# Expert stage: input turns carried across loop trips with one extra fetch per layer, and the half-residual update split in two

A Trainium2 kernel in raw Bass, reviewed for correctness before it was run.

## The reference

~~~python
import numpy as np
import jax
import jax.numpy as jnp
def _softmax(x, axis=-1):
    return jax.nn.softmax(x, axis=axis)
def _gelu(x):
    return jax.nn.gelu(x, approximate=True)
def _silu(x):
    return jax.nn.silu(x)
def _sigmoid(x):
    return jax.nn.sigmoid(x)
def _layernorm(x, axis=-1, eps=1e-05):
    m = jnp.mean(x, axis=axis, keepdims=True)
    v = jnp.var(x, axis=axis, keepdims=True)
    return (x - m) / jnp.sqrt(v + eps)
def _scatter_add(tgt, idx, src, axis=0):
    return tgt.at[idx].add(src)
def _segment_sum(src, seg, n):
    return jax.ops.segment_sum(src, seg, n)
kernel_name = 'mk_macaron_d1_jaxref_r8_df00b2'
def setup_inputs(seed: int=0):
    np.random.seed(seed)
    _w = jnp.asarray
    def _L0_attn_setup():
        import jax, jax.numpy as jnp
        import numpy as np
        D_MODEL = 128
        key = jax.random.key(seed)
        k1, k2, k3, k4 = jax.random.split(key, 4)
        B, T, D, E = (8, 256, 128, 128)
        x = jax.random.normal(k1, (B, T, D), dtype=jnp.float32)
        Wq = jax.random.normal(k2, (D, E), dtype=jnp.float32) * (1.0 / np.sqrt(D))
        Wk = jax.random.normal(k3, (D, E), dtype=jnp.float32) * (1.0 / np.sqrt(D))
        Wv = jax.random.normal(k4, (D, E), dtype=jnp.float32) * (1.0 / np.sqrt(D))
        return {'x': x, 'Wq': Wq, 'Wk': Wk, 'Wv': Wv}
    _L0_attn_in = _L0_attn_setup()
    def _L0_ffn_setup():
        import jax, jax.numpy as jnp
        import numpy as np
        B, S, H, NH, E, F = (4, 128, 128, 16, 8, 512)
        D = H // NH
        EPS = 1e-05
        def _layernorm(x, g, b):
            mu = jnp.mean(x, axis=-1, keepdims=True)
            var = jnp.var(x, axis=-1, keepdims=True)
            return (x - mu) * jax.lax.rsqrt(var + EPS) * g + b
        key = jax.random.key(seed)
        ks = jax.random.split(key, 16)
        s = 0.02
        return {'x': jax.random.normal(ks[0], (B, S, H), jnp.float32), 'ln1_g': jnp.ones((H,), jnp.float32), 'ln1_b': jnp.zeros((H,), jnp.float32), 'ln2_g': jnp.ones((H,), jnp.float32), 'ln2_b': jnp.zeros((H,), jnp.float32), 'wq': jax.random.normal(ks[1], (H, H), jnp.float32) * s, 'bq': jnp.zeros((H,), jnp.float32), 'wk': jax.random.normal(ks[2], (H, H), jnp.float32) * s, 'bk': jnp.zeros((H,), jnp.float32), 'wv': jax.random.normal(ks[3], (H, H), jnp.float32) * s, 'bv': jnp.zeros((H,), jnp.float32), 'wo': jax.random.normal(ks[4], (H, H), jnp.float32) * s, 'bo': jnp.zeros((H,), jnp.float32), 'gate_w': jax.random.normal(ks[5], (H, E), jnp.float32) * s, 'gate_b': jnp.zeros((E,), jnp.float32), 'w1': jax.random.normal(ks[6], (E, H, F), jnp.float32) * s, 'b1': jnp.zeros((E, F), jnp.float32), 'w2': jax.random.normal(ks[7], (E, F, H), jnp.float32) * s, 'b2': jnp.zeros((E, H), jnp.float32)}
    _L0_ffn_in = _L0_ffn_setup()
    _d = {'L0_attn_x': _L0_attn_in['x'], 'L0_attn_Wq': _L0_attn_in['Wq'], 'L0_attn_Wk': _L0_attn_in['Wk'], 'L0_attn_Wv': _L0_attn_in['Wv'], 'L0_ffn_ln1_g': _L0_ffn_in['ln1_g'], 'L0_ffn_ln1_b': _L0_ffn_in['ln1_b'], 'L0_ffn_ln2_g': _L0_ffn_in['ln2_g'], 'L0_ffn_ln2_b': _L0_ffn_in['ln2_b'], 'L0_ffn_wq': _L0_ffn_in['wq'], 'L0_ffn_bq': _L0_ffn_in['bq'], 'L0_ffn_wk': _L0_ffn_in['wk'], 'L0_ffn_bk': _L0_ffn_in['bk'], 'L0_ffn_wv': _L0_ffn_in['wv'], 'L0_ffn_bv': _L0_ffn_in['bv'], 'L0_ffn_wo': _L0_ffn_in['wo'], 'L0_ffn_bo': _L0_ffn_in['bo'], 'L0_ffn_gate_w': _L0_ffn_in['gate_w'], 'L0_ffn_gate_b': _L0_ffn_in['gate_b'], 'L0_ffn_w1': _L0_ffn_in['w1'], 'L0_ffn_b1': _L0_ffn_in['b1'], 'L0_ffn_w2': _L0_ffn_in['w2'], 'L0_ffn_b2': _L0_ffn_in['b2']}
    _x0 = _d['L0_attn_x']
    _d['L0_attn_x'] = jax.random.normal(jax.random.fold_in(jax.random.key(seed), 1), (4, 512, 128), dtype=_x0.dtype)
    del _x0
    return _d
def reference(L0_attn_x, L0_attn_Wq, L0_attn_Wk, L0_attn_Wv, L0_ffn_ln1_g, L0_ffn_ln1_b, L0_ffn_ln2_g, L0_ffn_ln2_b, L0_ffn_wq, L0_ffn_bq, L0_ffn_wk, L0_ffn_bk, L0_ffn_wv, L0_ffn_bv, L0_ffn_wo, L0_ffn_bo, L0_ffn_gate_w, L0_ffn_gate_b, L0_ffn_w1, L0_ffn_b1, L0_ffn_w2, L0_ffn_b2):
    def _L0_attn_ref(x, Wq, Wk, Wv):
        import jax, jax.numpy as jnp
        import numpy as np
        D_MODEL = 128
        T = x.shape[1]
        Q = x @ Wq
        K = x @ Wk
        V = x @ Wv
        scale = 1.0 / jnp.sqrt(jnp.asarray(D_MODEL, dtype=x.dtype))
        w = jnp.einsum('bte,bse->bts', Q, K) * scale
        causal = jnp.tril(jnp.ones((T, T), dtype=bool))
        w = jnp.where(causal, w, -jnp.inf)
        w = jax.nn.softmax(w, axis=-1)
        return w @ V
    def _L0_ffn_ref(x, ln1_g, ln1_b, ln2_g, ln2_b, wq, bq, wk, bk, wv, bv, wo, bo, gate_w, gate_b, w1, b1, w2, b2):
        import jax, jax.numpy as jnp
        import numpy as np
        B, S, H, NH, E, F = (4, 128, 128, 16, 8, 512)
        D = H // NH
        EPS = 1e-05
        def _layernorm(x, g, b):
            mu = jnp.mean(x, axis=-1, keepdims=True)
            var = jnp.var(x, axis=-1, keepdims=True)
            return (x - mu) * jax.lax.rsqrt(var + EPS) * g + b
        b, s, h = x.shape
        hn = _layernorm(x, ln1_g, ln1_b)
        q = (hn @ wq + bq).reshape(b, s, NH, D).transpose(0, 2, 1, 3)
        k = (hn @ wk + bk).reshape(b, s, NH, D).transpose(0, 2, 1, 3)
        v = (hn @ wv + bv).reshape(b, s, NH, D).transpose(0, 2, 1, 3)
        scores = jnp.einsum('bhqd,bhkd->bhqk', q, k) / jnp.sqrt(jnp.float32(D))
        attn = jax.nn.softmax(scores, axis=-1)
        o = jnp.einsum('bhqk,bhkd->bhqd', attn, v)
        o = o.transpose(0, 2, 1, 3).reshape(b, s, h)
        x = x + (o @ wo + bo)
        hn2 = _layernorm(x, ln2_g, ln2_b).reshape(-1, h)
        logits = hn2 @ gate_w + gate_b
        idx = jnp.argmax(logits, axis=-1)
        mid = jax.nn.relu(jnp.einsum('th,ehf->etf', hn2, w1) + b1[:, None, :])
        y = jnp.einsum('etf,efh->eth', mid, w2) + b2[:, None, :]
        moe = y[idx, jnp.arange(hn2.shape[0])]
        return x + moe.reshape(b, s, h)
    x = L0_attn_x
    x = x + 0.5 * _L0_ffn_ref(_layernorm(x, axis=-1), L0_ffn_ln1_g, L0_ffn_ln1_b, L0_ffn_ln2_g, L0_ffn_ln2_b, L0_ffn_wq, L0_ffn_bq, L0_ffn_wk, L0_ffn_bk, L0_ffn_wv, L0_ffn_bv, L0_ffn_wo, L0_ffn_bo, L0_ffn_gate_w, L0_ffn_gate_b, L0_ffn_w1, L0_ffn_b1, L0_ffn_w2, L0_ffn_b2)
    x = x + _L0_attn_ref(_layernorm(x, axis=-1), L0_attn_Wq, L0_attn_Wk, L0_attn_Wv)
    x = x + 0.5 * _L0_ffn_ref(_layernorm(x, axis=-1), L0_ffn_ln1_g, L0_ffn_ln1_b, L0_ffn_ln2_g, L0_ffn_ln2_b, L0_ffn_wq, L0_ffn_bq, L0_ffn_wk, L0_ffn_bk, L0_ffn_wv, L0_ffn_bv, L0_ffn_wo, L0_ffn_bo, L0_ffn_gate_w, L0_ffn_gate_b, L0_ffn_w1, L0_ffn_b1, L0_ffn_w2, L0_ffn_b2)
    return x
_drawn_inputs = setup_inputs
def setup_inputs(seed=0):
    import zlib
    import numpy as np
    out = dict(_drawn_inputs(seed))
    spreads = {'L0_ffn_ln1_g': (1.0, 0.6),
     'L0_ffn_ln1_b': (0.0, 0.8),
     'L0_ffn_ln2_g': (1.0, 0.2),
     'L0_ffn_ln2_b': (0.0, 0.403),
     'L0_ffn_bq': (0.0, 0.8),
     'L0_ffn_bk': (0.0, 0.8),
     'L0_ffn_bv': (0.0, 0.442),
     'L0_ffn_bo': (0.0, 0.1),
     'L0_ffn_gate_b': (0.0, 0.1),
     'L0_ffn_b1': (0.0, 0.45),
     'L0_ffn_b2': (0.0, 0.1)}
    factors = {'L0_ffn_wq': 8.0, 'L0_ffn_wk': 8.0, 'L0_ffn_wv': 7.476, 'L0_ffn_wo': 3.194}
    for name, (base, spread) in spreads.items():
        noise = np.random.default_rng([zlib.crc32(name.encode()), seed]).standard_normal(out[name].shape)
        drawn = base * np.exp(spread * noise) if base else spread * noise
        out[name] = jnp.asarray(drawn.astype(out[name].dtype))
    for name, factor in factors.items():
        out[name] = (out[name] * factor).astype(out[name].dtype)
    return out
~~~

## The kernel before

This version passed the check below.

Parts that the change does not touch are left out, as marked.

~~~python
from contextlib import ExitStack
import numpy as np
import concourse.bass as bass
from concourse import mybir
F32 = mybir.dt.float32
BF16 = mybir.dt.bfloat16
I32 = mybir.dt.int32
U32 = mybir.dt.uint32
ALU = mybir.AluOpType
ACT = mybir.ActivationFunctionType
AX = mybir.AxisListType
P = 128
B, T = 4, 512
TT = T // P
NT = B * TT
NH, HD = 16, 8
E, F = 8, 512
FC = F // P
EPS = 1e-5
GROUP = 4
GROUPS = NH // GROUP
PARTS = 3
Q_PART = (0, 0, 0, 1, 1, 2)
K_PART = (0, 1, 2, 0, 1, 0)
RUNS = ((0, 3), (3, 2), (5, 1))
STACK = len(Q_PART) * HD
SROWS = 2 * STACK
VW = HD + 1
TILES = NT + E - 1
TILES += TILES % 2
LDQK = 4
STORED = 2 * len(RUNS) * 16
_AT, _W = {}, 0
# ... lines 34 to 39 left out
PARAMS = _W
DEEP = 6
BEHIND = 3
EW = F + FC * P + FC + P
PREP_ORDER = (("x", 0), ("x", 1), ("u", 0), ("x", 2), ("u", 1), ("x", 3), ("u", 2), ("u", 3))
NEXT = ((0,), (1, 2), (3, 4), ())
PREPARED = sum(map(len, NEXT))
# ... lines 47 to 51 left out
class Tally:
# ... lines 53 to 60 left out
    def enter(self, i, per):
        self.base, self.per, self.start = i * per, per, self.n
    def leave(self, rounds):
        assert self.n - self.start == self.per, (self.n - self.start, self.per)
        self.n = self.start + rounds * self.per
# ... lines 66 to 95 left out
LATE = (6, 7)
TAIL = ("values", "max", "values", "max", "oT", "max", "OT", "max", "wo")
def at_end(k, u):
    return k == 2 * GROUPS - 1 and u in LATE
RING = ring_entries()
PER = len(RING)
RING_BANKS = (0, 1, 7)
PRO = 16 + 1 + 16
ORDER = list(RING)
DVE_READ = {key: sum(o[0] != "mT" for o in ORDER[:r + 1]) for key, r in RING.items()}
DPER = PER - 2 * GROUPS
DPRO = PRO - 1
def program(nc, x, params, experts, out):
    with ExitStack() as ctx:
        def sb(name, shape, dt=F32):
            return ctx.enter_context(nc.sbuf_tensor(name, shape, dt))
        def sem(name):
            return ctx.enter_context(nc.semaphore(name))
        q_dram = nc.dram_tensor("q_stacks", (B, NH, STACK, T), BF16).ap()
        k_dram = nc.dram_tensor("k_stacks", (B, NH, STACK, T), BF16).ap()
        n_dram = nc.dram_tensor("expert_in", (NT * P, P), F32).ap()
        y_dram = nc.dram_tensor("expert_out", ((NT + TILES) * P, P), F32).ap()
        par = sb("par", [P, PARAMS])
        X = sb("X", [P, NT, P])
        U = sb("U", [P, NT, P])
        N = sb("N", [P, NT, P])
        Nb = sb("Nb", [P, 2, TT, P])
        Y = sb("Y", [P, NT, P])
# ... lines 124 to 135 left out
        M = sb("M", [P, 2, TT, GROUP])
# ... lines 137 to 139 left out
        MT = sb("MT", [PARTS * GROUP, 2, T], BF16)
# ... lines 141 to 143 left out
        O = sb("O", [P, TT, P])
        OT = sb("OT", [P, T])
# ... lines 146 to 152 left out
        L = sb("L", [P, NT, E])
# ... lines 154 to 175 left out
        W = [flat[:, i * EW:(i + 1) * EW] for i in range(DEEP)]
# ... lines 177 to 182 left out
        PS = ctx.enter_context(nc.psum_tensor("PS", [P, 8, T], F32))
        def pr(name, rows=P):
            a, b = _AT[name]
            return par[0:rows, a:b]
        S = {n: sem(n) for n in (
# ... lines 188 to 207 left out
        def _(sp):
# ... lines 209 to 219 left out
            def load_stacks(i, b):
# ... lines 221 to 224 left out
                sp.dma_start(Vs[i][:, :, :, :].rearrange("p c h w -> p (c h w)"),
                             Vall[:, bass.ds(b, 1), :].rearrange("p o w -> p (o w)")).then_inc(S[f"v_loaded{i}"], 16)
            def load_max(n, buf, i, h0):
                sp.wait_ge(S["maxT_ready"], n)
# ... lines 229 to 231 left out
            def load_weights(j, i, through=None):
                e = sp.value_load(owni[0:1, bass.ds(j, 1)], min_val=0, max_val=E - 1)
                if through is not None:
                    sp.wait_ge(S["y_ready"], through)
                sp.dma_start(W[i], experts[bass.ds(e, 1), :, :].rearrange("o p w -> p (o w)")).then_inc(S[f"w_loaded{i}"], 16)
            for layer in range(2):
                for b in range(B):
                    n = layer * B + b
                    for part in range(PARTS):
                        for j, dst in ((0, q_dram), (1, k_dram)):
# ... lines 242 to 247 left out
                            src = parts[:, b % 2, j, Q_PART[g]:Q_PART[g] + 1, :].to_broadcast([P, count, T]) if j == 0 else \
                                parts[:, b % 2, j, 0:count, :]
                            sp.dma_start(to, src).then_inc(S[f"parts_stored{b % 2}"], 16)
                    if b == 0:
                        sp.wait_ge(S["parts_stored0"], STORED * (2 * layer + 1))
# ... lines 253 to 281 left out
                for i in range(DEEP):
                    load_weights(i, i)
                rounds = TILES // DEEP
                with sp.Fori(0, rounds - 1) as it:
                    for i in range(DEEP):
                        load_weights(it * DEEP + (DEEP + i), i, it * DEEP + (2 + layer * TILES + i + 1))
                for i in range(DEEP):
                    sp.wait_ge(S[f"y_stored{i}"], 16 * rounds * (layer + 1))
                for b in range(B):
                    sp.dma_start(Y[:, b * TT:(b + 1) * TT, :],
                                 y_dram[b * T:(b + 1) * T, :].rearrange("(t p) d -> p t d", p=P)).then_inc(S[f"y_loaded{b}"], 16)
            for b in range(B):
                sp.wait_ge(S["ffn_done"], B + b + 1)
                sp.dma_start(out[b * T:(b + 1) * T, :].rearrange("(t p) d -> p t d", p=P),
                             X[:, b * TT:(b + 1) * TT, :]).then_inc(S["x_stored"], 16)
            sp.wait_ge(S["x_stored"], 16 * B)
        @block.gpsimd
        def _(pool):
            step = Tally(S["pool_step"])
            link(pool, step, nc.gpsimd.memset(nhalf[:, :], -0.5))
            link(pool, step, nc.gpsimd.memset(zero[:, :, :], 0.0))
            nc.gpsimd.memset(Qs[0][:, :, :].bitcast(F32), 0.0).then_inc(S["q_clear"], 1)
            def inverse_deviations(layer, rows, b, shifted=False):
                t = slice(b * TT, (b + 1) * TT)
                n = stat_number(layer, rows, b)
                pool.wait_ge(S["stat_done"], n)
                if shifted:
                    step.add(nc.gpsimd.tensor_scalar(shift[:, t], mv[:, t, 0], -1.0, None, ALU.mult))
                link(pool, step, nc.gpsimd.tensor_scalar(rstd[:, t, 0], mv[:, t, 1], EPS, 1.0, ALU.add, ALU.mult))
                power = nc.gpsimd.tensor_tensor(rstd[:, t, 0], rstd[:, t, 0], nhalf[:, t], ALU.pow)
                if shifted:
                    link(pool, step, power)
                    power = nc.gpsimd.tensor_tensor(shift[:, t], shift[:, t], rstd[:, t, 0], ALU.mult)
                power.then_inc(S["rstd_ready"], 1)
            def last_part(layer, b):
                n = layer * B + b
                pool.wait_ge(S["mids_ready"], 2 * n + 2)
                nc.gpsimd.tensor_tensor(parts[:, b % 2, 1, 2, :], rest[:, b % 2, 1, :], parts[:, b % 2, 1, 1, :],
                                        ALU.subtract).then_inc(S["k_parts"], 1)
            def split_max(buf, ring_read):
                m, part = M[:, buf, :, :], Mp[:, buf, :, :, :]
                pool.wait_ge(S["ring_read"], ring_read)
                link(pool, step, nc.gpsimd.tensor_tensor(part[:, :, 0, :], m, zero[:, :, :], ALU.add))
                link(pool, step, nc.gpsimd.tensor_tensor(Mr[:, :, :], m, part[:, :, 0, :], ALU.subtract))
                link(pool, step, nc.gpsimd.tensor_tensor(part[:, :, 1, :], Mr[:, :, :], zero[:, :, :], ALU.add))
                nc.gpsimd.tensor_tensor(part[:, :, 2, :], Mr[:, :, :], part[:, :, 1, :], ALU.subtract).then_inc(S["max_split"], 1)
            def freed(layer, j):
                pool.wait_ge(S[f"y_stored{j % DEEP}"], 16 * (TILES // DEEP * layer + j // DEEP + 1))
                pool.sem_inc(S["yt_free"], 1)
            for layer in range(2):
                for rows, b in PREP_ORDER:
                    inverse_deviations(layer, rows, b, shifted=(rows == "u"))
                for b in range(B - 1):
                    last_part(layer, b)
                read0 = layer * (DPRO + 2 * DPER)
                split_max(0, read0 + 16)
                last_part(layer, B - 1)
                if layer == 0:
                    nc.gpsimd.memset(Qs[1][:, :, :].bitcast(F32), 0.0).then_inc(S["q_clear"], 1)
                with pool.Fori(0, 2) as it:
                    step.enter(it, 2 * GROUPS * 3)
                    for k in range(2 * GROUPS):
                        n_read = DVE_READ[("max",) + lookahead(k - 1, 7, 1)] if k else 0
                        split_max((k + 1) % 2, it * DPER + (read0 + DPRO + n_read))
                step.leave(2)
                for b in range(B):
                    inverse_deviations(layer, "ffn", b)
                pool.wait_ge(S["tokens_ready"], layer + 1)
                pool.wait_ge(S["n_stored"], 16 * B * (layer + 1))
                def fetch(j):
                    nc.gpsimd.indirect_dma_start(xt[:, j % DEEP, :], None, n_dram,
                                                 bass.IndirectOffsetOnAxis(tok_in[:, j:j + 1], 0)).then_inc(S[f"xt_loaded{j % DEEP}"], 16)
                for j in range(DEEP):
                    fetch(j)
                for j in range(TILES):
                    if j + DEEP < TILES:
                        pool.wait_ge(S["xt_full"], layer * TILES + j + 1)
                        fetch(j + DEEP)
                    pool.wait_ge(S["y_ready"], 2 + layer * TILES + j + 1)
                    nc.gpsimd.indirect_dma_start(y_dram, bass.IndirectOffsetOnAxis(tok_out[:, j:j + 1], 0),
                                                 yt[:, j % DEEP, :], None).then_inc(S[f"y_stored{j % DEEP}"], 16)
                    if j >= BEHIND:
                        freed(layer, j - BEHIND)
                for j in range(TILES - BEHIND, TILES):
                    freed(layer, j)
                if layer == 0:
                    for b in range(B):
                        inverse_deviations(layer, "attn", b)
        @block.tensor
        def _(pe):
            ident = pr("ident")
            mm = nc.tensor.matmul
            pe.wait_ge(S["loaded"], 16)
            pe.wait_ge(S["setup_done"], 1)
            def stage_prep(layer):
                for b in range(B):
                    n = layer * B + b
                    pe.wait_ge(S["rows_ready"], n + 1)
                    for c in range(TT):
                        last = nc.tensor.transpose(PS[:, 2, c * P:(c + 1) * P], Nb[:, b % 2, c, :], ident)
                    last.then_inc(S["hT_filled"], 1)
                    pe.wait_ge(S["hT_ready"], n + 1)
                    if b:
                        pe.wait_ge(S["rests_ready"], 2 * n)
                    for j, w in enumerate(("wq", "wk")):
                        mm(PS[:, 3 + j, :], pr(w), hT[:, b % 2, :], start=True, stop=True).then_inc(S["qkv_filled"], 1)
                    if b:
                        pe.wait_ge(S["v_read"], n)
                    for c in range(TT):
                        last = mm(PS[:, 5, c * P:(c + 1) * P], hT[:, b % 2, c * P:(c + 1) * P], pr("wv"), start=True, stop=True)
                    last.then_inc(S["qkv_filled"], 1)
                first_maxima(layer)
                second_maxima(layer)
            def max_scores(slot_, i, h, c):
                return mm(PS[:, slot_, :], Qs[i][0:SROWS, h, c * P:(c + 1) * P], Ks[i][0:SROWS, h // 2, :],
                          start=True, stop=True)
            def max_columns(slot_, buf):
                bank = PS[0:PARTS * GROUP, slot_, :].bitcast(BF16)
                for c in range(TT):
                    last = nc.tensor.transpose(bank[:, c * P:(c + 1) * P],
                                               Mp[:, buf, c, :, :].rearrange("p a j -> p (a j)"), identb[:, :])
                return last
            def first_maxima(layer):
                read0 = layer * (DPRO + 2 * DPER)
# ... lines 406 to 410 left out
            def second_maxima(layer):
# ... lines 412 to 415 left out
                for e in range(16):
                    if e == 2:
                        pe.wait_ge(S["maxT_ready"], splits + 1)
                    else:
                        pe.wait_ge(S["ring_read"], read0 + 15 + e if e < 2 else read0 + 14 + e)
                    max_scores(ring_bank(17 + e), 0, GROUP + e // TT, e % TT).then_inc(S["ring_full"], 1)
            def stage_heads(layer):
# ... lines 423 to 429 left out
                with pe.Fori(0, 2) as it:
                    def fill(key):
                        r = RING[key]
                        before = ORDER[r - 3]
                        if r >= 3 and before[0] == "mT":
                            pe.wait_ge(S["maxT_ready"], it * (2 * GROUPS) + (splits + 1 + before[1]))
                        else:
                            n = DVE_READ[before] if r >= 3 else 0
                            pe.wait_ge(S["ring_read"], it * DPER + (read0 + DPRO + n))
                        return ring_bank(PRO + r)
                    def max_pass(k, h, c):
                        kk = k % (2 * GROUPS)
# ... lines 442 to 453 left out
                    def head_rows(k):
                        s = fill(("oT", k))
                        pe.wait_ge(S["o_read"], it * (2 * GROUPS) + (layer * 4 * GROUPS + k + 1))
                        for c in range(TT):
                            last = nc.tensor.transpose(PS[:, s, c * P:(c + 1) * P], oS[:, k % 2, c * P:(c + 1) * P], ident)
                        last.then_inc(S["ring_full"], 1)
                    def outputs_T(i):
                        s = fill(("OT", i))
                        pe.wait_ge(S["ring_read"], it * DPER + (read0 + DPRO + DVE_READ["oT", GROUPS * (i + 1) - 1]))
                        for c in range(TT):
                            last = nc.tensor.transpose(PS[:, s, c * P:(c + 1) * P], O[:, c, :], ident)
                        last.then_inc(S["ring_full"], 1)
                    def project(i):
                        s = fill(("wo", i))
                        pe.wait_ge(S["ring_read"], it * DPER + (read0 + DPRO + DVE_READ["OT", i]))
                        for c in range(TT):
                            last = mm(PS[:, s, c * P:(c + 1) * P], OT[:, c * P:(c + 1) * P], pr("wo"), start=True, stop=True)
                        last.then_inc(S["ring_full"], 1)
                    for k in range(2 * GROUPS):
# ... lines 473 to 508 left out
                    for what in TAIL:
# ... lines 510 to 515 left out
                        elif what == "OT":
                            outputs_T(1)
                        else:
                            project(1)
            def logits(layer, b):
                pe.wait_ge(S["hT2_ready"], layer * B + b + 1)
                if b >= 2:
                    pe.wait_ge(S["logits_read"], layer * B + b - 1)
                for c in range(TT):
                    last = mm(PS[:, 4 + b % 2, c * E:(c + 1) * E], hT2[:, b, c * P:(c + 1) * P], pr("gate_w"), start=True, stop=True)
                last.then_inc(S["logits_full"], 1)
            def stage_routing(layer):
                for b in range(B):
                    pe.wait_ge(S["n_ready"], layer * B + b + 1)
                    for c in range(TT):
                        last = nc.tensor.transpose(PS[:, b, c * P:(c + 1) * P], N[:, b * TT + c, :], ident)
                    last.then_inc(S["hT2_filled"], 1)
                    if b:
                        logits(layer, b - 1)
                logits(layer, B - 1)
                pe.wait_ge(S["hot_ready"], layer + 1)
                flat = hot[:, :, :].rearrange("p t e -> p (t e)")
                mm(PS[:, 7, 0:P], pr("before"), flat, start=True, stop=True)
                mm(PS[:, 7, P:2 * P], pr("ones"), flat, start=True, stop=True).then_inc(S["ranks_full"], 1)
                for b in range(B):
                    pe.wait_ge(S["places_ready"], layer * B + b + 1)
                    for t in range(b * TT, (b + 1) * TT):
                        last = mm(PS[:, 6, 0:2 * TILES], atPlace[:, t, :], inTile[:, t, :, :].rearrange("p a j -> p (a j)"),
                                  start=(t == 0), stop=(t == NT - 1))
                last.then_inc(S["tokens_full"], 1)
            def stage_experts(layer):
                done, rounds = layer * TILES, TILES // DEEP
                with pe.Fori(0, rounds) as it:
                    def turn(i):
                        pe.wait_ge(S[f"xt_loaded{i}"], it * 16 + (layer * rounds * 16 + 16))
                        nc.tensor.transpose(PS[:, i % 2, 0:P], xt[:, i, :], ident).then_inc(S["xt_full"], 1)
                    def result(i):
                        pe.wait_ge(S["y_ready"], it * DEEP + (done + i + 1))
                        pe.wait_ge(S["mid_ready"], it * DEEP + (done + i + 1))
                        for c in range(FC):
                            last = mm(PS[:, 4 + i % 2, 0:P], mid[i % 2][:, c, :], W[i][:, F + c * P:F + (c + 1) * P],
                                      start=(c == 0), stop=(c == FC - 1))
                        last.then_inc(S["y_full"], 1)
                    turn(0)
                    for i in range(DEEP):
                        if i < DEEP - 1:
                            turn(i + 1)
                        pe.wait_ge(S[f"w_loaded{i}"], it * 16 + (layer * rounds * 16 + 16))
                        pe.wait_ge(S["xT_ready"], it * DEEP + (done + i + 1))
                        for c in range(FC):
                            last = mm(PS[:, 2 + i % 2, c * P:(c + 1) * P], W[i][:, c * P:(c + 1) * P], xT[i % 2][:, :],
                                      start=True, stop=True)
                        last.then_inc(S["mid_full"], 1)
                        if i:
                            result(i - 1)
                    result(DEEP - 1)
            def stage_attention():
                def front(b, c):
                    hb = hT[:, b % 2, :]
                    if c == 0:
                        pe.wait_ge(S["a_rows"], b + 1)
                        if b:
                            pe.wait_ge(S["a_v_read"], b)
                        for t in range(TT):
                            last = nc.tensor.transpose(PS[:, 0, t * P:(t + 1) * P], Nb[:, b % 2, t, :], ident)
                        last.then_inc(S["a_hT_filled"], 1)
                    elif c < 3:
                        pe.wait_ge(S["a_hT_ready"], b + 1)
                        if b:
                            pe.wait_ge(S["a_qk_read"], 2 * (b - 1) + c)
                        mm(PS[:, c, :], pr("aq" if c == 1 else "ak"), hb, start=True, stop=True).then_inc(S["a_qkv_full"], 1)
                    else:
                        for t in range(TT):
                            last = mm(PS[:, 0, t * P:(t + 1) * P], hb[:, t * P:(t + 1) * P], pr("av"), start=True, stop=True)
                        last.then_inc(S["a_qkv_full"], 1)
                def scores(b, c):
                    w, n = (c + 1) * P, b * TT + c
                    if c == 0:
                        pe.wait_ge(S["a_qk_read"], 2 * (b + 1))
# ... lines 595 to 598 left out
                def turned_read(b, c):
                    if c == TT - 1:
                        pe.wait_ge(S["a_pT3_read"], b + 1)
                    else:
                        pe.wait_ge(S["a_pT_read"], (TT - 1) * b + c + 1)
                def turn(b, c):
                    pe.wait_ge(S["a_exp"], b * TT + c + 1)
                    if b * TT + c >= 2:
                        turned_read((b * TT + c - 2) // TT, (c - 2) % TT)
                    for kc in range(c + 1):
                        last = nc.tensor.transpose(PS[:, 5 + c % 2, kc * P:(kc + 1) * P], AT_p[b % 2][:, c, kc * P:(kc + 1) * P], ident)
                    last.then_inc(S["a_pT_full"], 1)
                def sums(b, c):
# ... lines 612 to 623 left out
                for s in range(B + 1):
                    for c in range(TT):
                        if s < B:
                            scores(s, c)
                        if s:
                            turn(s - 1, c)
                        if s < B - 1:
                            front(s + 1, c)
# ... lines 632 to 641 left out
        def _(act):
            activation = nc.scalar.activation
            act.wait_ge(S["loaded"], 16)
            activation(amx[:, 0, 0:1], pr("row"), ACT.Exp, scale=-1.0)
            act.wait_ge(S["setup_done"], 1)
            def stage_prep(layer):
                def rows(b):
# ... lines 649 to 654 left out
                    last.then_inc(S["rows_ready"], 1)
                def turned(b):
                    act.wait_ge(S["hT_filled"], layer * B + b + 1)
                    activation(hT[:, b % 2, :], PS[:, 2, :], ACT.Identity, bias=pr("b1"), scale=pr("g1")).then_inc(S["hT_ready"], 1)
                def firsts(b):
                    n = layer * B + b
                    if n >= 2:
                        act.wait_ge(S[f"parts_stored{b % 2}"], n // 2 * STORED)
                    for j, bias in ((0, "bq"), (1, "bk")):
                        act.wait_ge(S["qkv_filled"], 3 * n + 1 + j)
                        activation(parts[:, b % 2, j, 0, :], PS[:, 3 + j, :], ACT.Identity, bias=pr(bias)).then_inc(S["firsts_ready"], 1)
                def mids(b):
                    for j in range(2):
# ... lines 668 to 706 left out
            def stage_routing(layer):
                for b in range(B):
                    act.wait_ge(S["hT2_filled"], layer * B + b + 1)
                    activation(hT2[:, b, :], PS[:, b, :], ACT.Identity, bias=pr("b2"), scale=pr("g2")).then_inc(S["hT2_ready"], 1)
            def stage_experts(layer):
                with act.Fori(0, TILES // DEEP) as it:
# ... lines 713 to 755 left out
        def _(dve):
# ... lines 757 to 761 left out
            def setup():
                dve.wait_ge(S["loaded"], 16)
                link(dve, step, v.tensor_copy(identb[:, :], pr("ident")))
                for name, n in (("pv_done", 2), ("exp_done", 2), ("y_ready", 2),
                                ("yt_free", DEEP), ("setup_done", 1)):
                    dve.sem_inc(S[name], n)
            def statistics(layer, rows, b, src):
                for t in range(b * TT, (b + 1) * TT):
                    step.add(v.bn_stats(stats[:, t, :], src[:, t, :]))
# ... lines 771 to 773 left out
                last.then_inc(S["stat_done"], 1)
            def normalise(layer, rows, b, dst, src):
                dve.wait_ge(S["rstd_ready"], stat_number(layer, rows, b))
                for c in range(TT):
# ... lines 778 to 829 left out
            def stage_heads(layer):
                start = layer * (PRO + 2 * PER)
                read0 = layer * (DPRO + 2 * DPER)
                with dve.Fori(0, 2) as it:
# ... lines 834 to 839 left out
                    def normalise_heads(k):
# ... lines 841 to 844 left out
                        v.tensor_tensor(O[:, :, h0:h0 + GROUP * HD].rearrange("p c (j d) -> p c j d", d=HD),
                                        bank[:, :, :, 0:HD], rden[:, :, :, :].to_broadcast([P, TT, GROUP, HD]),
                                        ALU.mult).then_inc(S["ring_read"], 1)
                    def outputs_T(i):
                        s = filled(("OT", i))
# ... lines 850 to 880 left out
            def stage_routing(layer):
# ... lines 882 to 884 left out
                def choose(b):
                    t = slice(b * TT, (b + 1) * TT)
                    gb = pr("gate_b").unsqueeze(1).to_broadcast([P, TT, E])
                    io = pr("iota").unsqueeze(1).to_broadcast([P, TT, E])
                    dve.wait_ge(S["logits_full"], layer * B + b + 1)
                    link(dve, step, v.tensor_tensor(L[:, t, :], PS[:, 4 + b % 2, 0:TT * E].rearrange("p (t e) -> p t e", e=E), gb, ALU.add))
                    dve.sem_inc(S["logits_read"], 1)
                    link(dve, step, v.tensor_reduce(mx[:, t, 0], L[:, t, :], AX.X, ALU.max))
                    link(dve, step, v.tensor_tensor(L2[:, t, :], L[:, t, :], mx[:, t, :].to_broadcast([P, TT, E]), ALU.is_equal))
                    link(dve, step, v.tensor_tensor(L[:, t, :], L2[:, t, :], io, ALU.mult))
                    link(dve, step, v.tensor_reduce(mx[:, t, 0], L[:, t, :], AX.X, ALU.min))
                    return v.tensor_tensor(hot[:, t, :], io, mx[:, t, :].to_broadcast([P, TT, E]), ALU.is_equal)
                statistics(layer, "ffn", 0, U)
                for b in range(B):
# ... lines 899 to 907 left out
                link(dve, step, v.tensor_copy(cumA[:, :, :], tot))
                src, dst, d = cumA, cumB, 1
                while d < NT:
                    step.add(v.tensor_copy(dst[:, 0:d, :], src[:, 0:d, :]))
                    link(dve, step, v.tensor_tensor(dst[:, d:NT, :], src[:, d:NT, :], src[:, 0:NT - d, :], ALU.add))
                    src, dst, d = dst, src, 2 * d
                link(dve, step, v.tensor_scalar(nt[:, :], src[:, NT - 1, :], float(P - 1), 1.0 / P, ALU.add, ALU.mult))
                link(dve, step, v.tensor_scalar(nti[:, :], nt[:, :], -0.498, None, ALU.add))
                link(dve, step, v.tensor_copy(nt[:, :], nti[:, :]))
# ... lines 917 to 922 left out
                link(dve, step, v.tensor_tensor(nt[:, :], ends[:, a, :], nt[:, :], ALU.subtract))
                link(dve, step, v.tensor_scalar(nt[:, :], nt[:, :], float(P), None, ALU.mult))
                link(dve, step, v.tensor_tensor(src[:, :, :], src[:, :, :], tot, ALU.subtract))
                link(dve, step, v.tensor_tensor(src[:, :, :], src[:, :, :], rank, ALU.add))
                link(dve, step, v.tensor_tensor(src[:, :, :], src[:, :, :], nt[:, :].unsqueeze(1).to_broadcast([P, NT, E]), ALU.add))
                link(dve, step, v.tensor_tensor(src[:, :, :], src[:, :, :], hot[:, :, :], ALU.mult))
                link(dve, step, v.tensor_reduce(slotf[:, :], src[:, :, :], AX.X, ALU.add))
                link(dve, step, v.tensor_scalar(tilei[:, :], slotf[:, :], 1.0 / P, -0.498, ALU.mult, ALU.add))
                link(dve, step, v.tensor_copy(tilef[:, :, 0], tilei[:, :]))
                step.add(v.scalar_tensor_tensor(placef[:, :, 0], tilef[:, :, 0], -float(P), slotf[:, :], ALU.mult, ALU.add))
                link(dve, step, v.tensor_tensor(isTile[:, :, :], pr("tile").unsqueeze(1).to_broadcast([P, NT, TILES]),
                                                tilef[:, :, :].to_broadcast([P, NT, TILES]), ALU.is_equal))
                v.tensor_tensor(inTile[:, :, 0, :], isTile[:, :, :], pr("back").unsqueeze(2).to_broadcast([P, NT, TILES]), ALU.mult)
                v.tensor_scalar(inTile[:, :, 1, :], isTile[:, :, :], pr("row"), None, ALU.mult)
                for b in range(B):
                    t = slice(b * TT, (b + 1) * TT)
                    v.tensor_tensor(atPlace[:, t, :], pr("place").unsqueeze(1).to_broadcast([P, TT, P]),
                                    placef[:, t, :].to_broadcast([P, TT, P]), ALU.is_equal).then_inc(S["places_ready"], 1)
                link(dve, step, v.tensor_tensor(owner[:, :, :], pr("tile").unsqueeze(2).to_broadcast([P, TILES, E]),
                                                ends[:, a, :].unsqueeze(1).to_broadcast([P, TILES, E]), ALU.is_ge))
                link(dve, step, v.tensor_reduce(ownf[:, :], owner[:, :, :], AX.X, ALU.add))
                v.tensor_scalar(owni[:, :], ownf[:, :], float(E - 1), None, ALU.min).then_inc(S["owners_ready"], 1)
                dve.wait_ge(S["tokens_full"], layer + 1)
                dve.wait_ge(S["owners_ready"], layer + 1)
                link(dve, step, v.tensor_scalar(toks[:, :], PS[:, 6, 0:TILES], float(P), float(NT * P), ALU.mult, ALU.add))
                link(dve, step, v.tensor_tensor(toks[:, :], toks[:, :], PS[:, 6, TILES:2 * TILES], ALU.add))
                step.add(v.tensor_scalar(tok_in[:, :], toks[:, :], float(NT * P - 1), None, ALU.min))
                link(dve, step, v.scalar_tensor_tensor(ownf[:, :], toks[:, :], float(NT * P), pr("slot"), ALU.is_equal, ALU.mult))
                v.tensor_tensor(tok_out[:, :], toks[:, :], ownf[:, :], ALU.add).then_inc(S["tokens_ready"], 1)
            def stage_experts(layer):
                done, rounds = layer * TILES, TILES // DEEP
                with dve.Fori(0, rounds) as it:
                    def turned(i):
                        dve.wait_ge(S["xt_full"], it * DEEP + (done + i + 1))
                        v.tensor_scalar(xT[i % 2][:, :], PS[:, i % 2, 0:P], pr("g2"), pr("b2"), ALU.mult, ALU.add).then_inc(S["xT_ready"], 1)
                    def result(i):
                        dve.wait_ge(S["yt_free"], it * DEEP + (done + i + 1))
                        dve.wait_ge(S["y_full"], it * DEEP + (done + i + 1))
                        v.tensor_tensor(yt[:, i, :], PS[:, 4 + i % 2, 0:P], W[i][:, 2 * F + FC:EW], ALU.add).then_inc(S["y_ready"], 1)
                    turned(0)
                    for i in range(DEEP):
                        if i < DEEP - 1:
                            turned(i + 1)
                        if i:
                            result(i - 1)
                    result(DEEP - 1)
            def finish_ffn(layer, b):
                dve.wait_ge(S[f"y_loaded{b}"], 16 * (layer + 1))
                t = slice(b * TT, (b + 1) * TT)
                link(dve, step, v.tensor_tensor(U[:, t, :], U[:, t, :], Y[:, t, :], ALU.add))
                v.scalar_tensor_tensor(X[:, t, :].rearrange("p t d -> p (t d)"), U[:, t, :].rearrange("p t d -> p (t d)"), 0.5,
                                       X[:, t, :].rearrange("p t d -> p (t d)"), ALU.mult, ALU.add).then_inc(S["ffn_done"], 1)
            def stage_attention():
                def updated(b):
                    finish_ffn(0, b)
                    dve.wait_ge(S["ffn_done"], b + 1)
                    statistics(0, "attn", b, X)
                def rows(b):
                    if b >= 2:
                        dve.wait_ge(S["a_hT_filled"], b - 1)
                    normalise(0, "attn", b, Nb[:, b % 2, :, :], X).then_inc(S["a_rows"], 1)
                def maxima(b, c):
                    w = (c + 1) * P
                    dve.wait_ge(S["a_s_full"], b * TT + c + 1)
                    bank = PS[:, 3 + c % 2, :]
                    link(dve, step, v.tensor_tensor(bank[:, w - P:w], bank[:, w - P:w], pr("causal"), ALU.add))
                    v.tensor_reduce(amx[:, b % 2, c:c + 1], bank[:, 0:w], AX.X, ALU.max, negate=True).then_inc(S["a_max"], 1)
                def turned(b, c):
                    w = (c + 1) * P
                    dve.wait_ge(S["a_pT_full"], b * TT + c + 1)
                    v.tensor_copy(AT_pT[c % 2][:, 0:w], PS[:, 5 + c % 2, 0:w]).then_inc(S["a_pT_read"], 1)
                def add_up(b):
                    dve.wait_ge(S["a_o_full"], b + 1)
                    t = slice(b * TT, (b + 1) * TT)
                    link(dve, step, v.reciprocal(arec[:, :, 0], asum[:, b % 2, :]))
                    v.tensor_tensor(tmp[:, :, :], PS[:, 7, :].rearrange("p (c d) -> p c d", d=P),
                                    arec[:, :, :].to_broadcast([P, TT, P]), ALU.mult).then_inc(S["a_o_read"], 1)
                    dve.wait_ge(S["a_o_read"], b + 1)
                    link(dve, step, v.tensor_tensor(X[:, t, :], X[:, t, :], tmp[:, :, :], ALU.add))
                updated(0)
                updated(1)
                rows(0)
# ... lines 1005 to 1007 left out
                for s in range(B + 1):
                    for c in range(TT):
                        if s < B:
                            maxima(s, c)
                        if s and c < TT - 1:
                            turned(s - 1, c)
                    if s < 2:
                        rows(s + 2)
# ... lines 1016 to 1028 left out
def kernel(**inputs):
# ... lines 1030 to 1037 left out
    for n in ("bv", "bo", "gate_b"):
        cols[n] = np.broadcast_to(a["ffn_" + n][None, :], cols[n].shape)
    for n, m in (("g1", "ln1_g"), ("b1", "ln1_b"), ("g2", "ln2_g"), ("b2", "ln2_b"), ("bq", "bq"), ("bk", "bk")):
        cols[n] = a["ffn_" + m][:, None]
    i, j = np.arange(P)[:, None], np.arange(P)[None, :]
    cols["ident"] = (i == j).astype(np.float32)
    cols["before"] = (i < j).astype(np.float32)
    cols["ones"] = np.ones((P, P), np.float32)
# ... lines 1046 to 1061 left out
    aps = [nc.dram_tensor(n, v.shape, F32, kind="ExternalInput").ap() for n, v in arrays.items()]
    out = nc.dram_tensor("out", (B * T, P), F32, kind="ExternalOutput").ap()
    program(nc, *aps, out)
    r = run(nc, [arrays], core_ids=[0])
    return r.results[0]["out"].reshape(B, T, P)
~~~

## The change

The expert loop used to start each round of six tiles by transposing tile 0 of that round, which stalled the tensor and vector engines at every round boundary. The new version turns the first tile before the loop, and each trip turns the first tile of the next round during its last step. One dummy gather per layer keeps the loop body uniform, so each layer now has 25 turns. The residual is also split: `X += 0.5*U` runs before the experts, and only `X += 0.5*Y` is left for after the results come back.

~~~diff
--- before.py
+++ after.py
@@ -348,15 +348,16 @@
                     inverse_deviations(layer, "ffn", b)
                 pool.wait_ge(S["tokens_ready"], layer + 1)
                 pool.wait_ge(S["n_stored"], 16 * B * (layer + 1))
                 def fetch(j):
+                    k = j % TILES
                     nc.gpsimd.indirect_dma_start(xt[:, j % DEEP, :], None, n_dram,
-                                                 bass.IndirectOffsetOnAxis(tok_in[:, j:j + 1], 0)).then_inc(S[f"xt_loaded{j % DEEP}"], 16)
+                                                 bass.IndirectOffsetOnAxis(tok_in[:, k:k + 1], 0)).then_inc(S[f"xt_loaded{j % DEEP}"], 16)
                 for j in range(DEEP):
                     fetch(j)
                 for j in range(TILES):
-                    if j + DEEP < TILES:
-                        pool.wait_ge(S["xt_full"], layer * TILES + j + 1)
+                    if j + DEEP <= TILES:
+                        pool.wait_ge(S["xt_full"], layer * (TILES + 1) + j + 1)
                         fetch(j + DEEP)
                     pool.wait_ge(S["y_ready"], 2 + layer * TILES + j + 1)
                     nc.gpsimd.indirect_dma_start(y_dram, bass.IndirectOffsetOnAxis(tok_out[:, j:j + 1], 0),
                                                  yt[:, j % DEEP, :], None).then_inc(S[f"y_stored{j % DEEP}"], 16)
@@ -544,25 +545,28 @@
                                   start=(t == 0), stop=(t == NT - 1))
                 last.then_inc(S["tokens_full"], 1)
             def stage_experts(layer):
                 done, rounds = layer * TILES, TILES // DEEP
+                turns = layer * (TILES + 1)
+                def turn(i, n):
+                    pe.wait_ge(S[f"xt_loaded{i}"], n)
+                    nc.tensor.transpose(PS[:, i % 2, 0:P], xt[:, i, :], ident).then_inc(S["xt_full"], 1)
+                turn(0, 16 * (layer * (rounds + 1) + 1))
                 with pe.Fori(0, rounds) as it:
-                    def turn(i):
-                        pe.wait_ge(S[f"xt_loaded{i}"], it * 16 + (layer * rounds * 16 + 16))
-                        nc.tensor.transpose(PS[:, i % 2, 0:P], xt[:, i, :], ident).then_inc(S["xt_full"], 1)
                     def result(i):
                         pe.wait_ge(S["y_ready"], it * DEEP + (done + i + 1))
                         pe.wait_ge(S["mid_ready"], it * DEEP + (done + i + 1))
                         for c in range(FC):
                             last = mm(PS[:, 4 + i % 2, 0:P], mid[i % 2][:, c, :], W[i][:, F + c * P:F + (c + 1) * P],
                                       start=(c == 0), stop=(c == FC - 1))
                         last.then_inc(S["y_full"], 1)
-                    turn(0)
                     for i in range(DEEP):
                         if i < DEEP - 1:
-                            turn(i + 1)
+                            turn(i + 1, it * 16 + 16 * (layer * rounds + 1))
+                        else:
+                            turn(0, it * 16 + 16 * (layer * (rounds + 1) + 2))
                         pe.wait_ge(S[f"w_loaded{i}"], it * 16 + (layer * rounds * 16 + 16))
-                        pe.wait_ge(S["xT_ready"], it * DEEP + (done + i + 1))
+                        pe.wait_ge(S["xT_ready"], it * DEEP + (turns + i + 1))
                         for c in range(FC):
                             last = mm(PS[:, 2 + i % 2, c * P:(c + 1) * P], W[i][:, c * P:(c + 1) * P], xT[i % 2][:, :],
                                       start=True, stop=True)
                         last.then_inc(S["mid_full"], 1)
@@ -950,29 +954,33 @@
                 link(dve, step, v.scalar_tensor_tensor(ownf[:, :], toks[:, :], float(NT * P), pr("slot"), ALU.is_equal, ALU.mult))
                 v.tensor_tensor(tok_out[:, :], toks[:, :], ownf[:, :], ALU.add).then_inc(S["tokens_ready"], 1)
             def stage_experts(layer):
                 done, rounds = layer * TILES, TILES // DEEP
+                for b in range(B):
+                    t = slice(b * TT, (b + 1) * TT)
+                    add_half(X[:, t, :], U[:, t, :])
+                def turned(i, n):
+                    dve.wait_ge(S["xt_full"], n)
+                    v.tensor_scalar(xT[i % 2][:, :], PS[:, i % 2, 0:P], pr("g2"), pr("b2"), ALU.mult, ALU.add).then_inc(S["xT_ready"], 1)
+                turns = layer * (TILES + 1)
+                turned(0, turns + 1)
                 with dve.Fori(0, rounds) as it:
-                    def turned(i):
-                        dve.wait_ge(S["xt_full"], it * DEEP + (done + i + 1))
-                        v.tensor_scalar(xT[i % 2][:, :], PS[:, i % 2, 0:P], pr("g2"), pr("b2"), ALU.mult, ALU.add).then_inc(S["xT_ready"], 1)
                     def result(i):
                         dve.wait_ge(S["yt_free"], it * DEEP + (done + i + 1))
                         dve.wait_ge(S["y_full"], it * DEEP + (done + i + 1))
                         v.tensor_tensor(yt[:, i, :], PS[:, 4 + i % 2, 0:P], W[i][:, 2 * F + FC:EW], ALU.add).then_inc(S["y_ready"], 1)
-                    turned(0)
                     for i in range(DEEP):
-                        if i < DEEP - 1:
-                            turned(i + 1)
+                        turned((i + 1) % DEEP, it * DEEP + (turns + i + 2))
                         if i:
                             result(i - 1)
                     result(DEEP - 1)
+            def add_half(dst, src):
+                return v.scalar_tensor_tensor(dst.rearrange("p t d -> p (t d)"), src.rearrange("p t d -> p (t d)"), 0.5,
+                                              dst.rearrange("p t d -> p (t d)"), ALU.mult, ALU.add)
             def finish_ffn(layer, b):
                 dve.wait_ge(S[f"y_loaded{b}"], 16 * (layer + 1))
                 t = slice(b * TT, (b + 1) * TT)
-                link(dve, step, v.tensor_tensor(U[:, t, :], U[:, t, :], Y[:, t, :], ALU.add))
-                v.scalar_tensor_tensor(X[:, t, :].rearrange("p t d -> p (t d)"), U[:, t, :].rearrange("p t d -> p (t d)"), 0.5,
-                                       X[:, t, :].rearrange("p t d -> p (t d)"), ALU.mult, ALU.add).then_inc(S["ffn_done"], 1)
+                add_half(X[:, t, :], Y[:, t, :]).then_inc(S["ffn_done"], 1)
             def stage_attention():
                 def updated(b):
                     finish_ffn(0, b)
                     dve.wait_ge(S["ffn_done"], b + 1)
~~~

## The check

The check is the build for the chip, then a run in the instruction-level simulator with its race detector on. The run must end, and the outputs must be finite and agree with the reference within bounds. The ways it can end:

A. it passes
B. a data race: two accesses to the same memory (SBUF, PSUM or DRAM) that nothing orders, a PSUM bank conflict among them
C. a semaphore race: a wait that different increments can meet, or an increment or clear that is not ordered with a wait and can change what the wait sees
D. deadlock or hang: instructions wait on each other for ever, whether the build finds the cycle, the simulator stops, or the run times out
E. NaN or inf turns up in an output or on the way
F. wrong values: finite, but they differ from the reference by more than the check allows
G. a read of memory that was never written or still holds another tile's data, or an access out of bounds
H. the build refuses the kernel: no space, an operand or instruction that the hardware rules do not allow, or a check of the builder such as low-precision accumulation
I. the chip stops the program with an error

## The review, before the run

Constants: `TILES` = 16+8-1 = 23, rounded up to 24. `DEEP` = 6, so rounds = 4. Turns and fetches per layer become 25; mids, results and stores stay at 24.

**xt_loaded counts.** Slot 0 is fetched for j = 0, 6, 12, 18, 24, five times per layer; the other slots four times.
- Layer 0, slot 0: `turn(0, 16*(layer*(rounds+1)+1))` waits 16, then `it*16 + 16*(layer*(rounds+1)+2)` waits 32, 48, 64, 80.
- Layer 1, slot 0: 96, then 112 to 160.
- Slots 1 to 5: 16 to 64, then 80 to 128.

All match. The dummy gather is itself awaited (80 and 160), so no DMA is left in flight.

**xt_full.** PE adds 1 + 4*6 = 25 per layer. Pool waits `layer*(TILES+1)+j+1` before `fetch(j+DEEP)`. The last is j = 18, which waits for turn 18, the previous reader of slot 0. DVE waits `turns+1`, then `it*DEEP + (turns+i+2)`, which ends at 25 and 50. Only PE increments this semaphore.

**xT_ready.** DVE adds 25 per layer. PE waits `it*DEEP + (turns+i+1)`, at most 24 in layer 0, and starts layer 1 at 26. The 25th increment is not awaited inside layer 0, so its effects need a check.

**Extra turn and PSUM bank 0.** The last `turned(0)` reads `PS[:, 0, 0:P]` and no `xT_ready` wait covers it. The next PE write to bank 0 is `front(0, 0)`, behind `pe.wait_ge(S["a_rows"], b + 1)`. DVE raises `a_rows` later in its own in-order stream. The kernel already relies on a later DVE increment covering earlier DVE work (`inTile` behind `places_ready`). In layer 1 no expert work follows.

**Banks and xT inside the loop.** Six is even, so parity alternates across the round boundary.
- `turn(0)` at i = 5 writes bank 0 after PE waited for `turned(4)` at step 4.
- The next trip's `turn(1)` writes bank 1 after the step 5 wait covered `turned(5)`.
- `turned(0)` overwrites `xT[0]` only after a transpose that PE issued behind the mids of step 4.

**Reuse across layers.** Layer 1's first six fetches have no `xt_full` wait. `tokens_ready` comes from DVE after it waited for turn 24 of layer 0, so slot 0, `tok_in` and `n_dram` are all past their last reader. `k = j % TILES` keeps the dummy column in bounds, and column 0 is a valid clamped index.

**Progress.** `turn(m+1)` needs Pool iteration m-5, whose predecessor waits for result m-6. That result is finished at step m-5. For turn 24, Pool at j = 18 needs results through 17, long done by PE step 23. `result(m)` needs tile m-6 freed, at Pool iteration m-3. No cycle.

**Residual split.** `U` already holds the post-attention sum, because the routing statistics read it. X + 0.5U + 0.5Y equals the old value up to rounding. The early `add_half` carries no increment. The later `xT_ready` increment covers it, and DVE then waits on `y_full` and `y_loaded` before `finish_ffn` touches `X` again. `ffn_done` still rises once per batch and is awaited before the attention statistics. Dropping one `link` only changes the Tally outside any counted loop. `add_half` is defined below `stage_experts` but in the same scope, ahead of the calls.

**Operands.** Both inputs of `scalar_tensor_tensor` are SBUF tensors starting at partition 0, and the merged dims are contiguous.

**Numerics.** The rounding change is about one fp32 ulp in `X`. Only a near tie in the second layer's argmax could amplify it, which is unlikely.

Least trusted: the unawaited 25th turn and its bank 0 read at the hand-over to attention. `a_rows` closes it. The remaining doubt is an omitted line that waits on `xt_full` or `xT_ready` with the old 24-per-layer stride.

A 92%, B 3%, C 1%, D 1%, E 0.5%, F 1.5%, G 0.5%, H 0.4%, I 0.1%.

Forecast: A

## The result

The version passed the check.

## Which parts matter

Each of these was run through the same check:

- the change without its part at lines 352 to 353 (from `nc.gpsimd.indirect_dma_start(xt[:, j % DEEP, :], None, n_dram,`) of the kernel before: was refused by the build ("IndexError: slice (Some(24), Some(25), None) for dimension 1 is out of range [0, 24] for [128, 24] /   line 1071, in kernel: program(nc, *aps, out) /   line 298, in program: @block.gpsimd")
- the change without its part at lines 548 to 564 (from `with pe.Fori(0, rounds) as it:`) of the kernel before: deadlocked ("DeadlockException: Deadlock detected! / simulate(): machine quiescent with 53 timeline(s) still parked — deadlock: /   core 0 I-1361: parked on SemWait { wait: SyncWait { sync_type: semaphore, id: 169, ant_name: Some("y_ready"), wait_mode: sem_ge_imm, wait_value: Some(25), wait_reg: None }, receive_overhead_ns: 8 }")

## Why

**What changed in the counts.** `TILES` is 24 and `DEEP` is 6, so there are 4 rounds. Fetches and turns become 25 per layer, while mids, results and stores stay at 24. The two semaphores that count turns, `xt_full` and `xT_ready`, therefore need a stride of 25, and those that count mids or results must keep 24. The per-slot semaphores count the fills or stores of their slot: five per layer for `xt_loaded0`, four for the others.

**xt_full.** PE raises it once before the loop and six times per trip, so 25 per layer. DVE's last wait in a layer is `it*DEEP + (turns + i + 2)`. With it = 3 and i = 5 that is 25 in layer 0 and 50 in layer 1. Pool waits `layer * (TILES + 1) + j + 1`.

The run without the PE part shows what one missing turn does. There PE makes 24 turns in layer 0, and by count DVE's `turned` in the last trip waits for 25. That wait stands before `result(4)`, which is tile 22. PE has no further turn in its layer 0 stage; its next one lies in layer 1's experts, behind attention, which waits on DVE.

At that point `y_ready` is 2 + 22 = 24. Pool's wait for tile 22 is `2 + layer * TILES + j + 1` = 25, which matches the parked wait in the message (`y_ready`, value 25). The report as printed does not name the DVE wait; that comes from the count.

**xt_loaded0.** Slot 0 is filled five times per layer. PE waits 16, then 32 to 80, and in layer 1 96, then 112 to 160. `fetch(24)` is issued at j = 18, behind `xt_full` ≥ 19. Turn 18, the 19th, had itself waited for the full count of `fetch(18)`. So two gathers never share this semaphore in flight. Keeping `layer * rounds` for slot 0 would let layer 1's first turn pass on the dummy's count, which is already 80 (not run).

**The extra gather's index.** `k = j % TILES` sends the 25th fetch to column 0. Without it the build refused `tok_in[:, 24:25]`: "slice (Some(24), Some(25), None) for dimension 1 is out of range [0, 24]".

**Bank 0 and xT across the round boundary.** Six is even, so the parity carries on. `turn(0)` at i = 5 writes bank 0 after PE's step 4 wait on `xT_ready` covered `turned(4)`, the last reader. DVE's `turned(0)` overwrites `xT[0]` after that transpose, which follows the step 4 mids on PE. An odd `DEEP` would put two neighbouring turns in one bank (not run).

**The 25th turn.** No `xT_ready` wait in its own layer covers its read of bank 0. PE's next visible write there is `front(0, 0)`, behind `pe.wait_ge(S["a_rows"], b + 1)`. DVE raises `a_rows` later in its stream. Layer 1's first `xT_ready` wait is `turns + 1` = 26, so the spare increment cannot stand in for a real one. With the old stride it would be 25, already met by the dummy turn (not run).

**The split residual.** X + 0.5·U, then + 0.5·Y, equals the old X + 0.5·(U + Y) up to rounding. DVE writes X early and reads it again in `finish_ffn`. The chain between runs from `xT_ready` through PE and `y_full` to DVE's own waits. `ffn_done` still rises once per batch.

**Not settled.** No run leaves out the residual split or Pool's new stride alone, so their safety rests on the passing run and the reading above. Some lines, ScalarE's expert stage among them, are not printed. Nothing shown says whether the loop became faster.

## On a chip

The pass does not show the chip's timing or any speed gain. The DMA skill page warns that two DMAs in flight on one semaphore can satisfy a wait early; by the code, `fetch(24)` starts only after `fetch(18)` was fully awaited, so the new gather keeps clear of that. No chip run is shown.

## The review in hindsight

The review was right. What decided it was counting each semaphore over both layers with its own stride: 25 for `xt_full` and `xT_ready`, five fills for `xt_loaded0`, four for the other slots, 24 for mids and results. The deadlock in the run without the PE part fits the count by which DVE and, behind it, Pool depend on the 25th turn. The build refusal confirms the line about `k = j % TILES`.

It also followed the turn that no `xT_ready` wait in its own layer covers, the last `turned(0)`, to `a_rows` rather than stopping at "no wait covers it". Its remaining doubt, a hidden wait with the old stride, was fairly stated: such a wait would sit in lines left out, and the pass shows none that did harm in that run.

One point was left implicit. The review listed slot 0's fetches and the `xt_full` wait at j = 18, but did not say that this wait also keeps `fetch(18)` and `fetch(24)` from being in flight together on `xt_loaded0`.

## What to carry to other kernels

When a software pipeline is skewed by one step and padded with a dummy item, list every semaphore and decide whether it counts the padded number or the real one, then work out the last wait of the first pass and the first wait of the second. The dummy needs a producer, a consumer and a legal index: here the run with the old PE code, which lacks the 25th turn, deadlocked, and the version without the index wrap was refused by the build. Follow the dummy's last unawaited access to the next reader and the next writer of that memory (in PSUM, of that bank).
